# A change to a kernel

A Trainium2 kernel in raw Bass. Each change is traced through the code before it is run; then its result is given, and at the end why.

## The inputs

The reference program's inputs, by name, type and shape:

~~~text
x: float32 [3125, 256]
src: int32 [50000]
dst: int32 [50000]
edge_type_16: int32 [50000]
edge_weight1: float32 [50000, 1]
L0_gnn_w1: float32 [16, 128, 2, 2]
L0_gnn_loop_w1: float32 [256, 256]
L0_gnn_b1: float32 [256]
L0_gnn_w2: float32 [16, 128, 2, 2]
L0_gnn_loop_w2: float32 [256, 256]
L0_gnn_b2: float32 [256]
L0_ffn_Wr: float32 [256, 8]
L0_ffn_br: float32 [8]
L0_ffn_W1: float32 [8, 256, 256]
L0_ffn_b1: float32 [8, 256]
L0_ffn_g1: float32 [8, 256]
L0_ffn_be1: float32 [8, 256]
L0_ffn_m1: float32 [8, 256]
L0_ffn_v1: float32 [8, 256]
L0_ffn_W2: float32 [8, 256, 256]
L0_ffn_b2: float32 [8, 256]
L0_ffn_g2: float32 [8, 256]
L0_ffn_be2: float32 [8, 256]
L0_ffn_m2: float32 [8, 256]
L0_ffn_v2: float32 [8, 256]
L0_ffn_Wo: float32 [8, 256, 256]
L0_ffn_bo: float32 [8, 256]
L1_gnn_W1: float32 [256, 256]
L1_gnn_b1: float32 [256]
L1_gnn_W2: float32 [256, 256]
L1_gnn_att_src: float32 [256]
L1_gnn_att_dst: float32 [256]
L1_gnn_b2: float32 [256]
L1_ffn_Wr: float32 [256, 8]
L1_ffn_br: float32 [8]
L1_ffn_W1: float32 [8, 256, 512]
L1_ffn_b1: float32 [8, 512]
L1_ffn_W2: float32 [8, 512, 256]
L1_ffn_b2: float32 [8, 256]
L1_ffn_gamma: float32 [256]
L1_ffn_beta: float32 [256]
L2_gnn_W_self: float32 [256, 256]
L2_gnn_W_neigh: float32 [256, 256]
L2_ffn_Wg: float32 [256, 8]
L2_ffn_bg: float32 [8]
L2_ffn_W1: float32 [8, 256, 1024]
L2_ffn_b1: float32 [8, 1024]
L2_ffn_W2: float32 [8, 1024, 256]
L2_ffn_b2: float32 [8, 256]
L3_gnn_W1: float32 [256, 256]
L3_gnn_a1_src: float32 [4, 64]
L3_gnn_a1_dst: float32 [4, 64]
L3_gnn_b1: float32 [256]
L3_gnn_ln_g: float32 [256]
L3_gnn_ln_b: float32 [256]
L3_gnn_W2: float32 [256, 256]
L3_gnn_a2_src: float32 [1, 256]
L3_gnn_a2_dst: float32 [1, 256]
L3_gnn_b2: float32 [256]
L3_ffn_attention_mask: float32 [8, 1, 1, 256]
L3_ffn_wr: float32 [256, 1]
L3_ffn_br: float32 [1]
L3_ffn_w1: float32 [256, 1024]
L3_ffn_b1: float32 [1024]
L3_ffn_w2: float32 [1024, 256]
L3_ffn_b2: float32 [256]
~~~

## The kernel

This version passes the check below. Parts that the changes do not touch are left out, as marked.

~~~python
from contextlib import ExitStack
import numpy as np
import concourse.bass as bass
from concourse import mybir
ALU = mybir.AluOpType
ACT = mybir.ActivationFunctionType
AX = mybir.AxisListType.X
F32 = mybir.dt.float32
BF16 = mybir.dt.bfloat16
I32 = mybir.dt.int32
U32 = mybir.dt.uint32
P = 128
D = 256
DC = D // P
N = 3125
NPT = 125
NT = N // NPT
# ... lines 18 to 26 left out
UN = 5
# ... lines 28 to 30 left out
TB = 256
# ... lines 32 to 36 left out
        self.eng, self.sem, self.n = eng, sem, 0
# ... lines 38 to 41 left out
def hold(eng, sem, count):
    eng.wait_ge(sem, count)
    eng.sem_inc(Net.passed[eng.engine], 1)
def start(eng, *sems):
    for sem in sems:
        eng.sem_inc(sem, 1)
def ahead(eng, sem, count):
    hold(eng, sem, count + 1)
class LoopChain:
    def __init__(self, eng, sem, i, per):
        self.eng, self.sem, self.i, self.per, self.n = eng, sem, i, per, 0
    def __call__(self, ins):
        ins.then_inc(self.sem, 1)
        self.n += 1
        hold(self.eng, self.sem, self.i * self.per + self.n)
    def all(self, steps):
        for ins in steps:
            ins.then_inc(self.sem, 1)
        self.n += len(steps)
        hold(self.eng, self.sem, self.i * self.per + self.n)
    def end(self):
        assert self.n == self.per, f"this loop's body makes {self.n} steps, not {self.per}"
# ... lines 64 to 77 left out
    def sem(self, name):
        self.sems.append(self.ctx.enter_context(self.nc.semaphore(f"{self.tag}_{name}")))
        return self.sems[-1]
# ... lines 81 to 93 left out
def setup(K):
    nc = K.nc
    with Phase(nc, "setup") as ph:
# ... lines 97 to 106 left out
        def _(dve):
# ... lines 108 to 114 left out
            dve.tensor_scalar(K.ident[:, :], K.row_f[:, :], K.col_f[:, 0:1], None, ALU.is_equal).then_inc(consts, 1)
# ... lines 116 to 124 left out
def sort_edges(K, rec, addr):
    nc = K.nc
    with Phase(nc, "sort") as ph:
# ... lines 128 to 170 left out
        def _(dve):
# ... lines 172 to 197 left out
            with dve.Fori(0, NT) as b:
                turn = LoopChain(dve, lstep, b, 5)
# ... lines 200 to 204 left out
                turn.end()
# ... lines 206 to 214 left out
            with dve.Fori(0, NT) as b:
                turn = LoopChain(dve, lstep2, b, 2)
# ... lines 217 to 219 left out
                turn.end()
# ... lines 221 to 239 left out
def edge_rows(K):
    nc = K.nc
    CB = KT // 4
    with Phase(nc, "edge_rows") as ph:
# ... lines 244 to 270 left out
        def _(pe):
            pe.wait_ge(taken, 4)
            pe.wait_ge(step, 4)
            for i, rows in enumerate((src_p, K.slot_dst)):
                for c in range(4):
                    pe.transpose(K.ps[0:CB, i * 4 + c, 0:P], rows[:, c * CB:(c + 1) * CB], K.ident[:, :]).then_inc(turned, 1)
# ... lines 277 to 287 left out
def relation_tables(K, tag, w_name, loop_name, pre, pre_steps, norm, scatter=None):
    nc = K.nc
    U = 14
    with Phase(nc, tag) as ph:
        loaded, prep, dchain = ph.sem("loaded"), ph.sem("prep"), ph.sem("dchain")
        s_pre, s_tr, s_xt, s_mm = ph.sem("pre"), ph.sem("tr"), ph.sem("xt"), ph.sem("mm")
# ... lines 294 to 300 left out
        xin, xt = ph.sb("xin", [P, UN, D]), ph.sb("xt", [P, UN, DC, P])
        stage = ph.sb("stage", [P, UN, R, DC, P])
        stats, mv = ph.sb("stats", [P, UN, 6]), ph.sb("mv", [P, UN, 2])
        s_var, s_rstd, s_free = ph.sem("var"), ph.sem("rstd"), ph.sem("free")
        if scatter is not None:
# ... lines 306 to 310 left out
        ps_t = [K.ps[:, 0, 0:D], K.ps[:, 1, 0:D]]
        banks = [2, 3, 4, 5]
        @block.sync
        def _(sp):
# ... lines 315 to 331 left out
            if scatter is not None:
# ... lines 333 to 335 left out
        def _(dve):
# ... lines 337 to 353 left out
            with dve.Fori(0, NT // UN) as it:
                turn = LoopChain(dve, dchain, it, pre_steps)
                if norm:
                    row_stats(turn, dve, stats, mv, [K.x[:, it * UN + u, :] for u in range(UN)])
                    dve.tensor_scalar(mv[:, :, 1], mv[:, :, 1], LN_EPS, None, ALU.add).then_inc(s_var, 1)
                    hold(dve, s_rstd, it + 1)
                    turn(dve.reciprocal(mv[:, :, 1], mv[:, :, 1]))
                for u in range(UN):
                    pre(dve, turn, it * UN + u, u, xin[:, u, :], mv, bias).then_inc(s_pre, 1)
                for u in range(UN):
                    t = it * UN + u
                    ahead(dve, s_free, it)
                    for q in (1, 3, 5, 7, 8):
                        ahead(dve, s_mm, t * NQ + q + 1)
# ... lines 368 to 374 left out
                turn.end()
        @block.scalar
        def _(act):
            start(act, s_xt, ev_act)
            with act.Fori(0, NT // UN) as it:
                if norm:
                    hold(act, s_var, it + 1)
                    act.sqrt(mv[:, :, 1], mv[:, :, 1]).then_inc(s_rstd, 1)
                for u in range(UN):
                    t = it * UN + u
                    hold(act, s_tr, t + 1)
                    if u == 0:
                        ahead(act, s_mm, it * (UN * NQ))
                    act.copy(xt[:, u, :, :], ps_t[u % 2].rearrange("p (c f) -> p c f", c=DC)).then_inc(s_xt, 1)
                    if u == 0:
                        ahead(act, s_free, it)
                    for q in (0, 2, 4, 6):
                        ahead(act, s_mm, t * NQ + q + 1)
# ... lines 393 to 395 left out
        if scatter is not None:
# ... lines 397 to 415 left out
        def _(pe):
            start(pe, s_mm)
            pe.wait_ge(prep, 7 + DC)
            pe.wait_ge(loaded, 64)
            with pe.Fori(0, NT // UN) as it:
                for u in range(UN):
                    t = it * UN + u
                    hold(pe, s_pre, t + 1)
                    ahead(pe, s_xt, t)
                    for c in range(DC):
                        mm = pe.transpose(ps_t[u % 2][:, c * P:(c + 1) * P], xin[:, u, c * P:(c + 1) * P], K.ident[:, :])
                    mm.then_inc(s_tr, 1)
                    ahead(pe, s_xt, t + 1)
                    for q in range(NQ - 1):
# ... lines 430 to 434 left out
                        pe.matmul(K.ps[:, banks[q % 4], :], xt[:, u, c, :],
                                  diag[:, c, rg * 4:rg * 4 + 4, :].rearrange("p r f -> p (r f)"),
                                  start=True, stop=True).then_inc(s_mm, 1)
                    for c in range(DC):
                        mm = pe.matmul(K.ps[:, 6, 0:D], xt[:, u, c, :], w_loop[:, c, :], start=c == 0, stop=c == DC - 1)
                    mm.then_inc(s_mm, 1)
def edge_sum(K, tag, table, rows, weights, count=False, heads=0):
# ... lines 442 to 445 left out
    W = heads * (D // heads + 1) if heads else D
    TCOLS = TW if heads else D
    with Phase(nc, tag) as ph:
        zeroed, s_idx, s_hot, s_mm, s_acc = (ph.sem(n) for n in ("zeroed", "idx", "hot", "mm", "acc"))
# ... lines 450 to 459 left out
        def _(act):
            with act.Fori(0, NG // RING) as it:
                for b in range(RING):
                    g = it * RING + b
                    hold(act, s_mm, (g + 1) * G)
                    act.copy(ring_idx[:, b, :], rows[:, bass.ds(g * G, G)]).then_inc(s_idx, 1)
        @block.gpsimd
        def _(pool):
            if count:
                pool.memset(one_b[:, :], 1.0).then_inc(s_one, 1)
            with pool.Fori(0, NG // RING) as it:
                for b in range(RING):
                    g = it * RING + b
                    hold(pool, s_idx, g + 1)
                    hold(pool, s_mm, (g + 1) * G)
# ... lines 475 to 478 left out
        def one_hot(dve, it, b):
            g = it * RING + b
            hold(dve, s_mm, (g + 1) * G)
            if heads > 1:
                hold(dve, gathered[b], (it + 1) * (16 * G))
            for u in range(G):
                k = g * G + u
                dst = K.slot_dst[:, bass.ds(k, 1)]
                if weights is None or heads > 1:
                    ins = dve.tensor_scalar(hot[:, b, u, :], K.row_f[:, :], dst, None, ALU.is_equal)
                else:
                    w = weights[:, bass.ds(k, 1), 0] if heads else weights[:, bass.ds(k, 1)]
                    ins = dve.tensor_scalar(hot[:, b, u, :], K.row_f[:, :], dst, w, ALU.is_equal, ALU.mult)
                ins.then_inc(s_hot, 1)
                if heads > 1:
                    wide = weights[:, bass.ds(k, 1), :].rearrange("p a h -> p (a h)").unsqueeze(2).to_broadcast([P, heads, W // heads])
                    dve.tensor_tensor(heads_of(msg[:, b, u, :], heads), heads_of(rows_in[:, b, u, :], heads), wide,
                                      ALU.mult).then_inc(s_hot, 1)
                if count:
                    dve.tensor_scalar(hot_b[:, b, u, :], K.row_b[:, :], dst, None, ALU.is_equal).then_inc(s_hot, 1)
        def add(dve, it, b):
            g = it * RING + b
            for q in range(GP):
                n = g * GP + q
                bank = (b * GP + q) % BANKS
                tile = nc.values_load(K.tile_of[0:1, bass.ds(g * G + q * PAIR, 1)], engines=[dve.engine], min_val=0,
                                      max_val=NT - 1, skip_runtime_bounds_check_because="it counts NT - 1 comparisons")
                hold(dve, s_mm, n * PAIR + PAIR + SLOTS)
                hold(dve, s_acc, n + BANKS)
                dve.tensor_tensor(K.acc[:, tile, 0:W], K.acc[:, tile, 0:W], K.ps[:, bank, 0:W], ALU.add).then_inc(s_acc, 1)
                if count:
                    hold(dve, s_deg, n + BANKS)
                    dve.tensor_tensor(K.degree[:, bass.ds(tile, 1)], K.degree[:, bass.ds(tile, 1)],
                                      K.ps[:, bank, D:D + 1], ALU.add).then_inc(s_deg, 1)
        @block.vector
        def _(dve):
            dve.sem_inc(s_acc, BANKS)
            dve.sem_inc(s_deg, BANKS)
            if not heads:
                dve.memset(K.acc[:, :, :], 0.0).then_inc(zeroed, 1)
                if count:
                    dve.memset(K.degree[:, :], 0.0).then_inc(zeroed, 1)
                dve.wait_ge(zeroed, 2 if count else 1)
            with dve.Fori(0, NG // RING) as it:
                ahead = 2 if heads > 1 else RING
                for b in range(RING + ahead):
                    if b < RING:
                        one_hot(dve, it, b)
                    if b >= ahead:
                        add(dve, it, b - ahead)
        @block.tensor
        def _(pe):
            pe.sem_inc(s_mm, SLOTS)
            if count:
                pe.wait_ge(s_one, 1)
            with pe.Fori(0, NG // RING) as it:
                for b in range(RING):
                    g = it * RING + b
                    hold(pe, gathered[b], (it + 1) * (16 * G))
                    hold(pe, s_hot, (g + 1) * (G * per))
                    for q in range(GP):
                        n = g * GP + q
                        bank = (b * GP + q) % BANKS
                        hold(pe, s_acc, n + 1)
                        if count:
                            hold(pe, s_deg, n + 1)
                        for i in range(PAIR):
                            u = q * PAIR + i
                            mm = pe.matmul(K.ps[:, bank, 0:W], hot[:, b, u, :], msg[:, b, u, 0:W],
                                           start=i == 0, stop=i == PAIR - 1)
                            if not count:
                                mm.then_inc(s_mm, 1)
                        for i in range(PAIR if count else 0):
                            u = q * PAIR + i
                            pe.matmul(K.ps[:, bank, D:D + 1], hot_b[:, b, u, :], one_b[:, :], start=i == 0,
                                      stop=i == PAIR - 1, skip_group_check=True).then_inc(s_mm, 1)
def node_pass(K, tag, w_names, vectors, pre, pre_steps, norm=None, post=None, post_steps=0, act_post=None,
              table=None, keep_xt=False, keep_xn=False, batch_post=None, batch_steps=0, gate_cols=0, gates_exp=True,
              ones_cols=None):
    nc = K.nc
# ... lines 559 to 565 stand in the diff
        w_sb = ph.sb("w", [P, DC, max(wide, 1)])
        vec = {n: ph.sb(f"vec_{n}", [P, c]) for n, c in vectors}
        xin, xt = ph.sb("xin", [P, UN, D]), ph.sb("xt", [P, UN, DC, P])
        stats, mv = ph.sb("stats", [P, UN, 6]), ph.sb("mv", [P, UN, 2])
        tools = Net()
        tools.vec, tools.mv, tools.ph, tools.xin = vec, mv, ph, xin
        tools.s_exp, tools.s_sum = s_exp, ph.sem("sum")
        tools.work = ph.sb("work", [P, UN, D])
        tools.work2 = ph.sb("work2", [P, UN, 64])
        tools.small = ph.sb("small", [P, UN, 4])
        block = ph.block()
        n_loads = (len(w_names) + len(vectors)) * 16
        ps_t = [K.ps[:, 0, 0:D], K.ps[:, 1, 0:D]]
        ps_y = [K.ps[:, 2 + u, :] for u in range(UN)]
        has_post, has_act, products = post is not None, act_post is not None, bool(w_names)
        @block.sync
        def _(sp):
            for n, name in enumerate(w_names):
                cols = wide // len(w_names)
                with nc.allow_non_contiguous_dma(reason="a weight vector by partitions"):
                    sp.dma_start(w_sb[:, :, n * cols:(n + 1) * cols],
                                 K.inp[name].rearrange("(c p) n -> p c n", p=P)).then_inc(loaded, 16)
            for name, c in vectors:
                v = K.inp[name]
                v = v.rearrange("h f -> (h f)") if len(v.shape) == 2 else v
                sp.dma_start(vec[name][:, :], v.partition_broadcast(P)).then_inc(loaded, 16)
            if table is not None:
                rows, ready = table
                if ones_cols is not None:
                    sp.wait_ge(s_ones, 1)
                with sp.Fori(0, NT // UN) as it:
                    if has_post:
                        ahead(sp, s_post, (it + 1) * UN)
                    if has_act:
                        ahead(sp, s_apost, (it + 1) * UN)
                    sp.dma_start(rows[bass.ds(it * (UN * P), UN * P), :].rearrange("(t p) f -> p t f", p=P),
                                 ready(it)).then_inc(s_stored, 16)
                sp.wait_ge(s_stored, NT // UN * 16)
        @block.vector
        def _(dve):
            start(dve, s_post)
            if ones_cols is not None:
# ... lines 608 to 625 stand in the diff
                        ahead(dve, s_mm, it * UN + u + 1)
                        post(dve, turn, it * UN + u, u, ps_y[u], tools).then_inc(s_post, 1)
                if batch_post is not None:
# ... lines 629 to 634 stand in the diff
            with act.Fori(0, NT // UN) as it:
                if norm is not None:
                    hold(act, s_var, it + 1)
                    act.sqrt(mv[:, :, 1], mv[:, :, 1]).then_inc(s_rstd, 1)
                for u in range(UN):
                    t = it * UN + u
                    hold(act, s_tr, t + 1)
                    if u == 0:
                        if products:
                            ahead(act, s_mm, it * UN)
                        if keep_xt:
                            ahead(act, s_kept, it * (UN * 2 if keep_xn else UN))
                    act.copy(xt[:, u, :, :], ps_t[u % 2].rearrange("p (c f) -> p c f", c=DC)).then_inc(s_xt, 1)
                if has_act:
                    for u in range(UN):
                        ahead(act, *((s_post, it * UN + u + 1) if has_post else (s_mm, it * UN + u + 1)))
                        act_post(act, it * UN + u, u, ps_y[u], tools).then_inc(s_apost, 1)
                if batch_post is not None and gates_exp:
                    hold(act, tools.s_sum, it + 1)
                    act.activation(tools.work2[:, :, 0:gate_cols], tools.work2[:, :, 0:gate_cols], ACT.Exp).then_inc(s_exp, 1)
        if keep_xt or keep_xn:
            @block.gpsimd
            def _(pool):
                start(pool, s_kept)
                with pool.Fori(0, NT // UN) as it:
                    for u in range(UN):
                        t = it * UN + u
                        if keep_xn:
                            hold(pool, s_pre, t + 1)
                            pool.tensor_copy(K.aux[:, t, :], xin[:, u, :]).then_inc(s_kept, 1)
                        if keep_xt:
                            ahead(pool, s_xt, t + 1)
                            pool.tensor_copy(K.xt[:, :, bass.ds(t * P, P)], xt[:, u, :, :]).then_inc(s_kept, 1)
        @block.tensor
        def _(pe):
            start(pe, s_mm)
            if n_loads:
                pe.wait_ge(loaded, n_loads)
            with pe.Fori(0, NT // UN) as it:
                for u in range(UN + 1):
                    if u < UN:
                        t = it * UN + u
                        hold(pe, s_pre, t + 1)
                        ahead(pe, s_xt, t - 1 if u > 1 else it * UN)
                        for c in range(DC):
                            mm = pe.transpose(ps_t[u % 2][:, c * P:(c + 1) * P], xin[:, u, c * P:(c + 1) * P], K.ident[:, :])
                        mm.then_inc(s_tr, 1)
                    if u > 0 and products:
                        v = u - 1
                        ahead(pe, s_xt, it * UN + v + 1)
                        if v == 0:
                            if has_post:
                                ahead(pe, s_post, it * UN)
                            if has_act:
                                ahead(pe, s_apost, it * UN)
                            if batch_post is not None:
                                ahead(pe, s_post, it)
                        for c in range(DC):
                            mm = pe.matmul(ps_y[v][:, 0:wide], xt[:, v, c, :], w_sb[:, c, :], start=c == 0, stop=c == DC - 1)
                        mm.then_inc(s_mm, 1)
def normed(K):
    def pre(dve, turn, t, u, xin, tools):
        return dve.tensor_scalar(xin, K.x[:, t, :], tools.mv[:, u, 0:1], tools.mv[:, u, 1:2], ALU.subtract, ALU.mult)
    return pre
def softmax_gates(K, bias_name, cols):
    def batch(dve, turn, it, ps, tools):
        logits = tools.work2[:, :, 0:cols]
        top = tools.small[:, :, 0]
        b = tools.vec[bias_name][:, :].unsqueeze(1).to_broadcast([P, UN, cols])
        turn(dve.tensor_tensor(logits, ps, b, ALU.add))
        turn(dve.tensor_reduce(top, logits, AX, ALU.max))
        dve.tensor_tensor(logits, logits, top.unsqueeze(2).to_broadcast([P, UN, cols]), ALU.subtract).then_inc(tools.s_sum, 1)
        hold(dve, tools.s_exp, it + 1)
        turn(dve.tensor_reduce(top, logits, AX, ALU.add))
        turn(dve.reciprocal(top, top))
        return dve.tensor_tensor(K.gate[:, bass.ds(it * UN, UN), :], logits, top.unsqueeze(2).to_broadcast([P, UN, cols]), ALU.mult)
    return batch
def dense_experts(K, tag):
    nc = K.nc
    NE = 8
    CH = UN * P
    HF = CH // 2
    with Phase(nc, tag) as ph:
        consts, prep, turned = ph.sem("consts"), ph.sem("prep"), ph.sem("turned")
        w_in = [ph.sem("w_in0"), ph.sem("w_in1")]
        s_one, s_h1, s_two, s_h2, s_out, s_add = (ph.sem(n) for n in ("one", "h1", "two", "h2", "out", "add"))
        s_gt, s_gc, s_go, s_fin, s_root = (ph.sem(n) for n in ("gt", "gc", "go", "fin", "root"))
        w1, w2, wo = (ph.sb(n, [P, 2, DC, D]) for n in ("w1", "w2", "wo"))
        bo = ph.sb("bo", [NE, D])
        raw = ph.sb("raw", [P, P])
        raw2 = ph.sb("raw2", [32, P])
        cst = ph.sb("cst", [P, 10, NE, DC])
        h1 = ph.sb("h1", [P, 2, DC, HF])
        h2 = ph.sb("h2", [P, DC, CH])
        gate_t, gate_c, s_copied = ph.sb("gate_t", [NE, 2, P]), ph.sb("gate_c", [P, NE]), ph.sem("copied")
        block = ph.block()
        ES = NE * DC
        order = ["b1", "g1", "be1", "m1", "v1", "b2", "g2", "be2", "m2", "v2"]
        B = {n: cst[:, i, :, :] for i, n in enumerate(order)}
        ps_one = [[K.ps[:, 0, 0:HF], K.ps[:, 1, 0:HF]], [K.ps[:, 2, 0:HF], K.ps[:, 3, 0:HF]]]
        ps_two = [[K.ps[:, 4, 0:HF], K.ps[:, 5, 0:HF]], [K.ps[:, 6, 0:HF], K.ps[:, 7, 0:HF]]]
        ps_out = [K.ps[:, 2, 0:D], K.ps[:, 3, 0:D]]
        NCH = NT // UN
        @block.sync
        def _(sp):
            for i, n in enumerate(order):
                rows = K.inp[f"L0_ffn_{n}"].rearrange("e (c p) -> (e c) p", p=P)
                dst = raw[i * ES:(i + 1) * ES, :] if i < 8 else raw2[(i - 8) * ES:(i - 7) * ES, :]
                sp.dma_start(dst, rows).then_inc(consts, 16)
            sp.dma_start(bo[:, :], K.inp["L0_ffn_bo"]).then_inc(consts, 16)
            with sp.Fori(0, NE // 2) as eo:
                for b in range(2):
                    ahead(sp, s_out, eo * (2 * NT) if b == 0 else eo * (2 * NT))
                    for name, w in (("W1", w1), ("W2", w2), ("Wo", wo)):
                        sp.dma_start(w[:, b, :, :], K.inp[f"L0_ffn_{name}"][bass.ds(eo * 2 + b, 1), :, :].rearrange(
                            "a (c p) n -> p (a c) n", p=P)).then_inc(w_in[b], 16)
        @block.vector
        def _(dve):
            start(dve, s_add, s_gc, s_fin)
            link = Chain(dve, prep)
            dve.wait_ge(turned, 2)
            flat = cst[:, :, :, :].rearrange("p a e c -> p (a e c)")
            link(dve.tensor_copy(flat[:, 0:8 * ES], K.ps[:, 0, 0:P]))
            link(dve.tensor_copy(flat[:, 8 * ES:10 * ES], K.ps[:, 1, 0:2 * ES]))
            for g, b, be, m, v in (("g1", "b1", "be1", "m1", "v1"), ("g2", "b2", "be2", "m2", "v2")):
                link(dve.tensor_scalar(B[v], B[v], 1e-3, None, ALU.add))
            dve.wait_ge(s_root, 2)
            for g, b, be, m, v in (("g1", "b1", "be1", "m1", "v1"), ("g2", "b2", "be2", "m2", "v2")):
                link(dve.reciprocal(B[v], B[v]))
                link(dve.tensor_tensor(B[g], B[g], B[v], ALU.mult))
                link(dve.tensor_tensor(B[b], B[b], B[m], ALU.subtract))
                link(dve.tensor_tensor(B[b], B[b], B[g], ALU.mult))
                link(dve.tensor_tensor(B[be], B[be], B[b], ALU.add))
            with dve.Fori(0, NE) as e:
                with dve.Fori(0, NCH) as ch:
                    n = e * NT + ch * UN
                    for u in range(UN):
                        t = ch * UN + u
                        ahead(dve, s_out, n + u + 1)
                        dve.scalar_tensor_tensor(out=K.x[:, t, :], in0=ps_out[u % 2],
                                                 scalar=K.gate[:, t, bass.ds(e, 1)],
                                                 in1=K.x[:, t, :], op0=ALU.mult, op1=ALU.add).then_inc(s_add, 1)
            with dve.Fori(0, NT) as t:
# ... lines 778 to 806 left out
        def _(pe):
            start(pe, s_two, s_out, s_gt)
            pe.wait_ge(consts, 11 * 16)
            pe.transpose(K.ps[:, 0, 0:P], raw[:, :], K.ident[:, :]).then_inc(turned, 1)
            pe.transpose(K.ps[:, 1, 0:32], raw2[:, :], K.ident[0:32, 0:32]).then_inc(turned, 1)
            pe.wait_ge(prep, 2)
            with pe.Fori(0, NE // 2) as eo:
                for b in range(2):
                    hold(pe, w_in[b], (eo + 1) * 48)
                    with pe.Fori(0, NCH) as ch:
# ... lines 817 to 819 left out
                        for h in range(2):
                            if h == 1:
                                ahead(pe, s_add, m)
                            for oc in range(DC):
                                for c in range(DC):
                                    mm = pe.matmul(ps_one[h][oc], w1[:, b, c, oc * P:(oc + 1) * P],
                                                   K.xt[:, c, bass.ds(ch * CH + h * HF, HF)], start=c == 0, stop=c == DC - 1)
# ... lines 827 to 844 left out
            with pe.Fori(0, NT) as t:
                ahead(pe, s_gc, t)
                hold(pe, s_copied, t + 1)
                pe.transpose(K.ps[0:NE, 0, 0:P], gate_c[:, :], K.ident[:, :]).then_inc(s_gt, 1)
# ... lines 849 to 873 left out
def edge_weights(K, tag, heads, self_tiles):
# ... lines 875 to 878 left out
    NE = KT // GE
# ... lines 880 to 883 left out
    with Phase(nc, tag) as ph:
# ... lines 885 to 887 left out
        s_hot2, s_back, s_logit, s_exp, mchain = (ph.sem(n) for n in ("hot2", "back", "logit", "exp", "mchain"))
# ... lines 889 to 990 left out
        def _(dve):
# ... lines 992 to 999 left out
            with dve.Fori(0, NE // 2) as it:
                turn = LoopChain(dve, lchain, it, 2 * (1 + 2 * (GE // SB) + 2))
# ... lines 1002 to 1040 left out
                turn.end()
            dve.wait_ge(s_red, NE * BK + 2)
            with dve.Fori(0, NT // MU) as it:
                turn = LoopChain(dve, mchain, it, 3 * MU)
# ... lines 1045 to 1050 left out
                turn.end()
# ... lines 1052 to 1066 left out
            with dve.Fori(0, NE // 2) as it:
                turn = LoopChain(dve, lchain2, it, 4)
# ... lines 1069 to 1080 left out
                turn.end()
        @block.tensor
        def _(pe):
# ... lines 1084 to 1087 left out
            with pe.Fori(0, NE // 2) as it:
# ... lines 1089 to 1101 left out
                for b in range(2):
# ... lines 1103 to 1105 left out
                    for j in range(GE // QB):
                        for h in range(H):
# ... lines 1108 to 1110 left out
                            for i in range(QB):
# ... lines 1112 to 1114 left out
                                mm = pe.matmul(bank[:, i * P:(i + 1) * P], ring_e[:, b, u, h:h + 1].to_broadcast([P, P]),
                                               K.ident[:, :], start=False, stop=True)
# ... lines 1117 to 1128 left out
def finish_attention(K, tag, heads, bias_name, relu=False, to_aux=False):
# ... lines 1130 to 1196 left out
def wide_experts(K, tag, turns, pairs, HC, act, load, target):
# ... lines 1198 to 1201 left out
    with Phase(nc, tag) as ph:
# ... lines 1203 to 1251 left out
        def _(pe):
            start(pe, s_out)
            with pe.Fori(0, turns) as eo:
                for b in range(pairs):
                    hold(pe, w_in[b], (eo + 1) * 64)
                    with pe.Fori(0, NCH) as ch:
                        n = ((eo * pairs + b) * NCH + ch) * (HC * 2)
                        m = (eo * pairs + b) * NT + ch * UN
                        for hc in range(HC):
                            for half in range(2):
# ... lines 1262 to 1264 left out
                                for c in range(DC):
                                    mm = pe.matmul(ps_one[q % 4], w1[:, b, c, hc * P:(hc + 1) * P],
                                                   K.xt[:, c, bass.ds(ch * CH + half * HF, HF)], start=c == 0, stop=c == DC - 1)
# ... lines 1268 to 1275 left out
def route_tokens(K, tag):
    nc = K.nc
    NE = 8
    NS = NB_X * TB
    with Phase(nc, tag) as ph:
# ... lines 1281 to 1310 left out
        def _(dve):
# ... lines 1312 to 1328 left out
            wide = [P, NT, NE]
            link(dve.tensor_tensor(incl[:, :, :], incl[:, :, :], tot[:, :, :], ALU.subtract))
            link(dve.tensor_tensor(incl[:, :, :], incl[:, :, :], first[:, :].unsqueeze(1).to_broadcast(wide), ALU.add))
# ... lines 1332 to 1347 left out
            for i in range(2):
                link(dve.tensor_tensor(tmp[:, :, :], slot[:, :, :], s12[:, i, :].unsqueeze(2).to_broadcast(wide), ALU.is_equal))
# ... lines 1350 to 1378 left out
def sorted_experts(K, tag, load, act, HC):
    nc = K.nc
    QT = TB // P
    with Phase(nc, tag) as ph:
        w_in = [ph.sem(f"w_in{b}") for b in range(2)]
        s_tr, s_xt, s_one, s_h, s_out, s_y, s_free = (ph.sem(n) for n in ("tr", "xt", "one", "h", "out", "y", "free"))
# ... lines 1385 to 1387 left out
        xs, xt = ph.sb("xs", [P, 2, QT, D]), ph.sb("xt", [P, 2, DC, TB])
        h, y = ph.sb("h", [P, 2, HC, TB]), ph.sb("y", [P, 2, QT, D])
        block = ph.block()
        ps_t = K.ps[:, 0:DC, 0:TB]
# ... lines 1392 to 1408 left out
        def _(pe):
            pe.sem_inc(s_out, 2 * QT)
            with pe.Fori(0, NB_X // 2) as it:
                for b in range(2):
                    n = it * 2 + b
                    hold(pe, w_in[b], (it + 1) * 80)
                    hold(pe, s_xt, n + 1)
                    for q in range(QT):
                        for c in range(DC):
                            mm = pe.transpose(ps_t[:, c, q * P:(q + 1) * P], xs[:, b, q, c * P:(c + 1) * P], K.ident[:, :])
                    mm.then_inc(s_tr, 1)
                    hold(pe, s_xt, n + 2)
                    for hc in range(HC):
                        hold(pe, s_h, n * HC + hc + 1)
                        for c in range(DC):
                            mm = pe.matmul(ps_one[hc % 4], w1[:, b, c, hc * P:(hc + 1) * P], xt[:, b, c, :],
# ... lines 1425 to 1434 left out
        def _(sc):
            sc.sem_inc(s_xt, 1)
            sc.sem_inc(s_h, 4)
            with sc.Fori(0, NB_X // 2) as it:
                for b in range(2):
                    n = it * 2 + b
                    hold(sc, s_tr, n + 1)
                    hold(sc, s_out, (n + 1) * QT)
                    sc.copy(xt[:, b, :, :], ps_t).then_inc(s_xt, 1)
# ... lines 1444 to 1468 left out
def combine_experts(K, tag):
    nc = K.nc
    with Phase(nc, tag) as ph:
# ... lines 1472 to 1487 left out
        def _(dve):
            dve.sem_inc(s_add, 1)
            with dve.Fori(0, NT // UN) as it:
                turn = LoopChain(dve, lchain, it, 2)
# ... lines 1492 to 1497 left out
                turn.end()
def route_two(K, tag):
    nc = K.nc
    NE, CAP = 8, float(-(-N * 5 // (4 * 8)))
    with Phase(nc, tag) as ph:
# ... lines 1503 to 1526 left out
        def _(dve):
            link = Chain(dve, step)
            real = K.xt[:, :, :].rearrange("p c (t n) -> p c t n", n=P)[:, :, :, 0:NPT]
# ... lines 1530 to 1554 left out
def add_normed(K, tag, gamma_name, beta_name):
    nc = K.nc
    with Phase(nc, tag) as ph:
        loaded, chain, s_var, s_rstd = (ph.sem(n) for n in ("loaded", "chain", "var", "rstd"))
# ... lines 1559 to 1566 left out
        def _(sc):
            with sc.Fori(0, NT // UN) as it:
                hold(sc, s_var, it + 1)
                sc.sqrt(mv[:, :, 1], mv[:, :, 1]).then_inc(s_rstd, 1)
        @block.vector
        def _(dve):
            dve.wait_ge(loaded, 32)
            with dve.Fori(0, NT // UN) as it:
                turn = LoopChain(dve, chain, it, 2 * UN + 1 + 4)
                row_stats(turn, dve, stats, mv, [K.aux[:, it * UN + u, :] for u in range(UN)])
                dve.tensor_scalar(mv[:, :, 1], mv[:, :, 1], LN_EPS, None, ALU.add).then_inc(s_var, 1)
                hold(dve, s_rstd, it + 1)
                turn(dve.reciprocal(mv[:, :, 1], mv[:, :, 1]))
                rows = K.aux[:, bass.ds(it * UN, UN), :]
                wide = [P, UN, D]
                turn(dve.tensor_tensor(rows, rows, mv[:, :, 0].unsqueeze(2).to_broadcast(wide), ALU.subtract))
                turn(dve.tensor_tensor(rows, rows, mv[:, :, 1].unsqueeze(2).to_broadcast(wide), ALU.mult))
                turn(dve.tensor_tensor(rows, rows, gamma[:, :].unsqueeze(1).to_broadcast(wide), ALU.mult))
                x_rows = K.x[:, bass.ds(it * UN, UN), :]
                turn(dve.tensor_tensor(x_rows, x_rows, rows, ALU.add))
                turn.end()
            dve.tensor_tensor(K.x[:, :, :], K.x[:, :, :], beta[:, :].unsqueeze(1).to_broadcast([P, NT, D]), ALU.add)
def top_two_gates(K, bias_name, cols):
    def batch(dve, turn, it, ps, tools):
        logits, best, marked = (tools.work2[:, :, i * 8:i * 8 + 8] for i in range(3))
        top = tools.small[:, :, 0]
        wide = [P, UN, cols]
        b = tools.vec[bias_name][:, :].unsqueeze(1).to_broadcast(wide)
# ... lines 1595 to 1601 left out
        dve.tensor_tensor(logits, logits, top.unsqueeze(2).to_broadcast(wide), ALU.subtract).then_inc(tools.s_sum, 1)
        hold(dve, tools.s_exp, it + 1)
        turn(dve.scalar_tensor_tensor(out=logits, in0=marked, scalar=-BIG, in1=logits, op0=ALU.is_equal, op1=ALU.mult))
        turn(dve.tensor_reduce(top, logits, AX, ALU.add))
        turn(dve.reciprocal(top, top))
        return dve.tensor_tensor(K.gate[:, bass.ds(it * UN, UN), :], logits, top.unsqueeze(2).to_broadcast(wide), ALU.mult)
    return batch, 6 + 2 * UN
def largest_gates(K, tag, count):
    nc = K.nc
    with Phase(nc, tag) as ph:
# ... lines 1612 to 1629 left out
        def _(dve):
            link = Chain(dve, step)
            wide = [P, NT, NPT]
            eye = K.ident[:, 0:NPT].unsqueeze(1).to_broadcast(wide)
            dve.tensor_tensor(diag[:, :, :], eye, K.token_w[:, :].unsqueeze(2).to_broadcast(wide), ALU.mult).then_inc(s_diag, 1)
# ... lines 1635 to 1641 left out
            with dve.Fori(0, NT) as t:
                turn = LoopChain(dve, lchain, t, 3)
# ... lines 1644 to 1649 left out
                turn.end()
# ... lines 1651 to 1663 left out
def build(nc, inp, out, upto=99):
    K = Net()
    K.nc, K.inp = nc, inp
    ctx = ExitStack()
    with ctx:
# ... lines 1669 to 1673 left out
        K.ps = ctx.enter_context(nc.psum_tensor("ps", [P, 8, 512], F32))
        K.x = sb("x_nodes", [P, NT, D])
        K.acc = sb("acc", [P, NT, TW])
        K.loop_out = K.aux = sb("aux", [P, NT, D])
        K.row_f, K.row_b = sb("row_f", [P, P]), sb("row_b", [P, P], BF16)
        K.col_f = sb("col_f", [P, 1])
        K.ident, K.ident_b = sb("ident", [P, P]), sb("ident_b", [P, P], BF16)
        K.before, K.ones = sb("before", [P, P]), sb("ones", [P, P])
        K.tile_of, K.rel_row, K.src_row = (sb(n, [P, KT], I32) for n in ("tile_of", "rel_row", "src_row"))
        K.slot_dst, K.slot_w = sb("slot_dst", [P, KT]), sb("slot_w", [P, KT])
        K.degree = sb("degree", [P, NT])
        K.rec_dram = nc.dram_tensor("rec_dram", [KT * P + EC, 4], F32).ap()
        K.rel_table = nc.dram_tensor("rel_table", [NPAD, R, D], F32).ap()
        K.node_table = nc.dram_tensor("node_table", [NPAD, D], F32).ap()
        K.att_table = nc.dram_tensor("att_table", [NPAD, TW], F32).ap()
        K.dinv = sb("dinv", [P, NT])
        K.pair_rows = nc.dram_tensor("pair_rows", [2, KT, P], BF16).ap()
        rel_rows = K.rel_table.rearrange("n r f -> (n r) f")
        setup(K)
        def pre_norm(dve, turn, t, u, xin, mv, bias):
            return dve.tensor_scalar(xin, K.x[:, t, :], mv[:, u, 0:1], mv[:, u, 1:2], ALU.subtract, ALU.mult)
        def pre_hidden(dve, turn, t, u, xin, mv, bias):
            turn(dve.tensor_tensor(xin, K.acc[:, t, 0:D], bias[:, :], ALU.add))
            turn(dve.tensor_tensor(xin, xin, K.loop_out[:, t, :], ALU.add))
            return dve.tensor_scalar(xin, xin, 0.0, None, ALU.max)
# ... lines 1699 to 1703 left out
        K.src_tile, K.tile_f = sb("src_tile", [P, KT]), sb("tile_f", [P, KT])
        K.in_tile = sb("in_tile", [NT, KT], BF16)
# ... lines 1706 to 1710 left out
        if upto >= 1:
            K.xt = sb("xt_nodes", [P, DC, NPAD])
            K.gate = sb("gate", [P, NT, 8])
            node_pass(K, "prep0", ["L0_ffn_Wr"], [("L0_ffn_br", 8)], normed(K), 0, norm=lambda t: K.x[:, t, :],
                      keep_xt=True, batch_post=softmax_gates(K, "L0_ffn_br", 8), batch_steps=4, gate_cols=8)
            dense_experts(K, "experts0")
        if upto >= 2:
# ... lines 1718 to 1726 left out
            node_pass(K, "gcn", ["L1_gnn_W1"], [], normed(K), 0, norm=lambda t: K.x[:, t, :], post=scaled,
                      table=(K.node_table, aux_rows))
            edge_sum(K, "sum3", K.node_table, K.src_row, None)
            def gcn_out(dve, turn, t, u, xin, tools):
                turn(dve.tensor_tensor(xin, K.acc[:, t, 0:D], K.aux[:, t, :], ALU.add))
                turn(dve.scalar_tensor_tensor(out=xin, in0=xin, scalar=K.dinv[:, bass.ds(t, 1)],
                                              in1=tools.vec["L1_gnn_b1"][:, :], op0=ALU.mult, op1=ALU.add))
                return dve.tensor_scalar(xin, xin, 0.0, None, ALU.max)
            post, act_post, n = attention_rows(K, 1, "L1_gnn_att_src", "L1_gnn_att_dst")
            node_pass(K, "gat1", ["L1_gnn_W2"], [("L1_gnn_b1", D), ("L1_gnn_att_src", D), ("L1_gnn_att_dst", D)],
                      gcn_out, 2, post=post, post_steps=n, act_post=act_post, table=(K.att_table, acc_rows),
# ... lines 1738 to 1741 left out
        if upto >= 3:
            K.pick = sb("pick", [P, 2], I32)
            node_pass(K, "prep1", [], [], normed(K), 0, norm=lambda t: K.x[:, t, :], keep_xt=True, keep_xn=True)
# ... lines 1745 to 1755 left out
        if upto >= 4:
# ... lines 1757 to 1765 left out
            node_pass(K, "sage", ["L2_gnn_W_neigh", "L2_gnn_W_self"], [], normed(K), 0, norm=lambda t: K.x[:, t, :],
                      post=max_k, post_steps=2 + MAXK // 4, table=(K.node_table, aux_rows))
            edge_sum(K, "sum4", K.node_table, K.src_row, None)
            add_mean(K, "res2")
        if upto >= 5:
# ... lines 1771 to 1781 left out
            node_pass(K, "prep2", ["L2_ffn_Wg"], [("L2_ffn_bg", 8)], normed(K), 0, norm=lambda t: K.x[:, t, :],
                      keep_xn=True, batch_post=gates, batch_steps=n, gate_cols=8)
# ... lines 1784 to 1786 left out
        if upto >= 6:
            LOOPED = 1250 // NPT
            post, act_post, n = attention_rows(K, 4, "L3_gnn_a1_src", "L3_gnn_a1_dst")
            node_pass(K, "gat2", ["L3_gnn_W1"], [("L3_gnn_a1_src", D), ("L3_gnn_a1_dst", D)], normed(K), 0,
                      norm=lambda t: K.x[:, t, :], post=post, post_steps=n, act_post=act_post, table=(K.att_table, acc_rows),
# ... lines 1792 to 1795 left out
            def mid_norm(dve, turn, t, u, xin, tools):
                turn(dve.tensor_scalar(xin, K.aux[:, t, :], tools.mv[:, u, 0:1], tools.mv[:, u, 1:2], ALU.subtract, ALU.mult))
                turn(dve.tensor_tensor(xin, xin, tools.vec["L3_gnn_ln_g"][:, :], ALU.mult))
                turn(dve.tensor_tensor(xin, xin, tools.vec["L3_gnn_ln_b"][:, :], ALU.add))
                return dve.tensor_scalar(xin, xin, 0.0, None, ALU.max)
            post, act_post, n = attention_rows(K, 1, "L3_gnn_a2_src", "L3_gnn_a2_dst")
            node_pass(K, "gat3", ["L3_gnn_W2"], [(f"L3_gnn_{v}", D) for v in ("ln_g", "ln_b", "a2_src", "a2_dst")],
                      mid_norm, 3, norm=lambda t: K.aux[:, t, :], post=post, post_steps=n, act_post=act_post,
# ... lines 1804 to 1807 left out
        if upto >= 7:
# ... lines 1809 to 1817 left out
            node_pass(K, "prep3", ["L3_ffn_wr"], [("L3_ffn_br", 1)], normed(K), 0, norm=lambda t: K.x[:, t, :],
                      keep_xt=True, keep_xn=True, batch_post=token_weights, gate_cols=1, gates_exp=False)
# ... lines 1820 to 1839 left out
~~~

## The check

Each version is built for the chip and then run in the instruction-level simulator with its race detector on. The run must end, and the outputs must be finite and agree with the reference within bounds. A version can fail by a data race, a semaphore race, a deadlock, NaN or inf, wrong values, a read of memory that it has not written, or a refusal by the build. The simulator fills memory that was never written with NaN and refuses most reads of bytes that still belong to an earlier tile.

## Change 1, to the kernel above

~~~diff
--- before.py
+++ after.py
@@ -559,7 +559,7 @@
     wide = D * len(w_names) if w_names and not gate_cols else gate_cols
     with Phase(nc, tag) as ph:
         loaded, s_stored = ph.sem("loaded"), ph.sem("stored")
-        dchain, s_var, s_rstd = ph.sem("dchain"), ph.sem("var"), ph.sem("rstd")
+        dchain, bchain, s_var, s_rstd = ph.sem("dchain"), ph.sem("bchain"), ph.sem("var"), ph.sem("rstd")
         s_pre, s_tr, s_xt, s_mm = ph.sem("pre"), ph.sem("tr"), ph.sem("xt"), ph.sem("mm")
         s_ones = ph.sem("ones")
         s_post, s_apost, s_kept, s_exp = ph.sem("post"), ph.sem("apost"), ph.sem("kept"), ph.sem("exp")
@@ -608,18 +608,22 @@
                 dve.memset(ones_cols, 1.0).then_inc(s_ones, 1)
             if n_loads:
                 dve.wait_ge(loaded, n_loads)
-            with dve.Fori(0, NT // UN) as it:
-                turn = LoopChain(dve, dchain, it,
-                                 pre_steps * UN + (2 * UN + 1) * (norm is not None) + post_steps * UN + batch_steps)
+            def front(it):
+                turn = LoopChain(dve, dchain, it, pre_steps * UN + (2 * UN + 1) * (norm is not None))
                 if norm is not None:
                     row_stats(turn, dve, stats, mv, [norm(it * UN + u) for u in range(UN)])
                     dve.tensor_scalar(mv[:, :, 1], mv[:, :, 1], LN_EPS, None, ALU.add).then_inc(s_var, 1)
                     hold(dve, s_rstd, it + 1)
                     turn(dve.reciprocal(mv[:, :, 1], mv[:, :, 1]))
+                if not isinstance(it, int):
+                    hold(dve, s_tr, it * UN)
+                if keep_xn:
+                    ahead(dve, s_kept, it * (UN * 2 if keep_xt else UN))
                 for u in range(UN):
-                    if keep_xn and u == 0:
-                        ahead(dve, s_kept, it * (UN * 2 if keep_xt else UN))
                     pre(dve, turn, it * UN + u, u, xin[:, u, :], tools).then_inc(s_pre, 1)
+                turn.end()
+            def back(it):
+                turn = LoopChain(dve, bchain, it, post_steps * UN + batch_steps)
                 if has_post:
                     ahead(dve, s_post, it * UN)
                     for u in range(UN):
@@ -629,6 +633,11 @@
                     ahead(dve, s_mm, it * UN + UN)
                     batch_post(dve, turn, it, K.ps[:, 2:2 + UN, 0:gate_cols], tools).then_inc(s_post, 1)
                 turn.end()
+            front(0)
+            with dve.Fori(1, NT // UN) as it:
+                front(it)
+                back(it - 1)
+            back(NT // UN - 1)
         @block.scalar
         def _(act):
             start(act, s_xt, s_apost)
~~~

### Trace

1. The hunks in order.
 - Hunk 1: adds a semaphore `bchain` beside `dchain` in every `node_pass` phase.
 - Hunk 2: splits the DVE loop body. `front(it)` holds statistics, sqrt handshake and `pre`; it touches `stats`, `mv`, `xin`, `dchain`, `s_var`, `s_rstd`, `s_pre`, and newly waits on `s_tr`. `back(it)` starts with a `LoopChain` on `bchain` and the post part (`s_post`, banks 2 to 6).
 - Hunk 3: the schedule becomes `front(0)`, a loop over 1..4 of `front(it)` then `back(it - 1)`, and `back(4)`. The ACT, Pool and PE programs are not altered.

2. Trips: NT = 3125 / 125 = 25 and UN = 5, so 5 trips. DVE order is F0, F1, B0, F2, B1, F3, B2, F4, B3, B4. Every front and back runs once per index.

3. Chain counts. Does each `LoopChain` still meet its assertion in `end`? For `prep0`, `pre_steps` is 0 and `norm` is given, so `dchain` has per = 2*5+1 = 11. The call `row_stats(turn, ...)` with five rows accounts for 2*UN = 10; its body is left out, but `add_normed` budgets `2 * UN + 1 + 4` around the same call, one reciprocal and four printed turns, which confirms the 10. The reciprocal is the 11th. The back has per = 0 + 4, and `softmax_gates` makes four `turn` calls: the add, the max, the sum and the reciprocal. The subtract counts on `s_sum`, and the last product goes to `s_post`. Front waits run to 11, 22, up to 55 and back waits to 4, 8, up to 20, each on its own semaphore. The counts close.

4. Legality of the integer trips. `front(0)` gives `K.x[:, 0, :]` and a `LoopChain` with i = 0; `back(4)` gives `bass.ds(20, 5)` into `K.gate`, whose middle dimension is 25. In the loop, `it - 1` is 0..3. Indices stay in range, and no operand moves to another engine or memory.

5. First trip of `prep0`, whose arguments are `norm=...`, `keep_xt=True`, `batch_post=softmax_gates(...)`, with `gates_exp` at its default True and no `post` or `act_post`. F0: the add increments `s_var` to 1. ACT, at `hold(act, s_var, it + 1)` with it = 0, passes, runs `sqrt` and sets `s_rstd` to 1. DVE passes `hold(dve, s_rstd, it + 1)` = 1, takes the reciprocal, skips the `s_tr` hold since `it` is an int, and five `pre` steps bring `s_pre` to 5.

6. PE on trip 0: does it progress far enough? `hold(pe, s_pre, t + 1)` asks for 1..5, and all are there. `ahead(pe, s_xt, ...)` starts from the 1 that ACT gives by `start(act, s_xt, s_apost)`. The five transpose pairs bring `s_tr` to 5, each released by an ACT copy where needed. At v = 0, `ahead(pe, s_post, it)` needs 1, which `start(dve, s_post)` supplied. The products bring `s_mm` to 1 + 5 = 6.

7. ACT on trip 0: copies for u = 0..4 need `s_tr` 1..5; at u = 0 `ahead(act, s_mm, 0)` needs 1 and `ahead(act, s_kept, 0)` needs 1, both given by the starts. `s_xt` reaches 6. `has_act` is false. Then `if batch_post is not None and gates_exp:` is taken, and ACT stands at `hold(act, tools.s_sum, 1)`.

8. Who raises `s_sum`? The only increment in this phase is in `softmax_gates`: `dve.tensor_tensor(logits, logits, ..., ALU.subtract).then_inc(tools.s_sum, 1)`. It runs inside `batch_post`, which now sits in `back(it)`. For index 0 that is B0, which DVE issues after F1.

9. DVE in F1: `row_stats` runs with it = 1; then the add raises `s_var` to 2, and `hold(dve, s_rstd, it + 1)` asks for `s_rstd` >= 2. The only increment of `s_rstd` is ACT's `sqrt`, once per ACT trip, at the head of the body. The second one belongs to ACT trip 1, which ACT reaches only after the `Exp` at the end of trip 0.

10. Can ACT pass the Exp wait by any other path? Its program is one stream: the wait stands ahead of the trip-1 `sqrt`, and the Trainium skill states that each engine has its own instruction stream and program counter, and that the ScalarE queue is strict FIFO. Thus ACT waits for `s_sum` >= 1 from B0, DVE waits for `s_rstd` >= 2 before B0, and the two waits form a cycle. No start credit exists on either semaphore: `start(act, s_xt, s_apost)` and `start(dve, s_post)` name neither. In the version before, the batch of trip 0 came before the statistics of trip 1, so this cycle did not exist.

11. Could another engine break it? PE on trip 1 holds at `s_pre` >= 6, which F1 would give after the reciprocal. Pool on trip 0 copies five `xt` tiles under `keep_xt`, then at trip 1 needs `ahead(pool, s_xt, 6)` = 7, while `s_xt` is 6. Sync has no table here and only its loads. None touches `s_sum` or `s_rstd`, so all engines end up blocked.

12. Could a race show up in F1 before the stall? F1's statistics overwrite `stats` and `mv` after F0's `pre` steps, which read `mv` as scalars on the same engine. F0's reciprocal finished under its `turn` hold before `pre`. The Trainium skill's measured warning concerns a read after a write left unwaited, and does not clear this direction. The body of `row_stats` is left out, so its inner waits cannot be read. ACT's trip-0 `sqrt` on `mv` is ordered by the DVE hold on `s_rstd` = 1. The new write of `xin` comes after the blocked hold and is not reached; there the added `hold(dve, s_tr, it * UN)` = 5 would cover the transposes of trip 0. No conflict appears in the printed lines.

13. Earlier phases: `setup`, sorting and the relation tables do not call `node_pass` in the printed lines, and `prep0` is the first printed call. Lines 1706 to 1710 are left out; nothing rests on them.

14. Other calls, briefly. `gat2` and `gat3` have `norm` with `post` and `act_post`: ACT trip 0 waits `ahead(act, s_post, 1)` = 2, raised in B0, while F1 again waits for `s_rstd` = 2, the same cycle. `prep2` passes `gates` with `gates_exp` at its default, so ACT trip 0 again waits for a batch that now follows F1. `prep1`, with no back work, and `prep3`, with `gates_exp=False`, escape it, but come after `prep0`.

15. Weighing. The cycle in `prep0` between `hold(dve, s_rstd, 2)` and `hold(act, tools.s_sum, 1)` depends on no timing and is met on every schedule in DVE's second front. The possible race of step 12 is not supported by the printed lines. The forecast is a deadlock in `prep0`.

Verdict before the run: it deadlocks (chance of passing: 2 in 100).

### Result

The version deadlocked.

~~~text
DeadlockException: Deadlock detected!
simulate(): machine quiescent with 5 timeline(s) still parked — deadlock:
  Core 0: DVE waits for ACT, ACT waits for DVE.
  The program has branches, so an instruction said to be still to come may never run.
  Core 0: DVE is stuck at I-4328 (EventSemaphore, just before kernel.py:617): prep0_rstd (Sem184) is 1 and must be >= 2. ACT I-4414 (Activation, kernel.py:647) adds 1 on each pass of its loop, and ACT is stuck in that loop at I-4447.
  Core 0: ACT is stuck at I-4447 (EventSemaphore, just before kernel.py:663): prep0_sum (Sem194) is 0 and must be >= 1. DVE I-4361 (TensorTensor, kernel.py:715) would add 1, but comes 18 instructions after I-4328, where DVE is stuck; 1 more instruction would add to it.
  Core 0: PE is stuck at I-4534 (EventSemaphore, just before kernel.py:689): prep0_pre (Sem185) is 5 and must be >= 6. DVE I-4336 (TensorScalarPtr, kernel.py:706) would add 1, but comes 5 instructions after I-4328, where DVE is stuck; 4 more instructions would add to it.
  Core 0: SP is stuck at I-4611 (EventSemaphore, just before kernel.py:75): barrier_Pool_Activation_PE_DVE_SP_release (Sem97) is 0 and must be >= 1. PL I-4614 (EventSemaphore) would add 4, but comes 24 instructions after I-4464, where PL is stuck; 63 more instructions would add to it.
  Core 0: PL is stuck at I-4464 (EventSemaphore, just before kernel.py:676): prep0_xt (Sem187) is 6 and must be >= 7. ACT I-4425 (TensorCopy, kernel.py:656) adds 1 on each pass of its loop, and ACT is stuck in that loop at I-4447; 4 more instructions would add to it.
~~~

## Trying a fix

Step 10 found this cycle: DVE parked on prep0_rstd 1 of 2, ACT on prep0_sum 0 of 1. ACT's next `sqrt` must precede its `act_post` and `Exp` but follow its current copies, since later copies need products that wait for `s_apost`. This also cures step 14's phases.

~~~diff
--- before.py
+++ after.py
@@ -642,8 +642,9 @@
         def _(act):
             start(act, s_xt, s_apost)
-            with act.Fori(0, NT // UN) as it:
+            def root(it):
                 if norm is not None:
                     hold(act, s_var, it + 1)
                     act.sqrt(mv[:, :, 1], mv[:, :, 1]).then_inc(s_rstd, 1)
+            def take(it):
                 for u in range(UN):
                     t = it * UN + u
@@ -655,4 +656,5 @@
                             ahead(act, s_kept, it * (UN * 2 if keep_xn else UN))
                     act.copy(xt[:, u, :, :], ps_t[u % 2].rearrange("p (c f) -> p c f", c=DC)).then_inc(s_xt, 1)
+            def finish(it):
                 if has_act:
                     for u in range(UN):
@@ -662,4 +664,11 @@
                     hold(act, tools.s_sum, it + 1)
                     act.activation(tools.work2[:, :, 0:gate_cols], tools.work2[:, :, 0:gate_cols], ACT.Exp).then_inc(s_exp, 1)
+            root(0)
+            take(0)
+            with act.Fori(1, NT // UN) as it:
+                root(it)
+                finish(it - 1)
+                take(it)
+            finish(NT // UN - 1)
         if keep_xt or keep_xn:
             @block.gpsimd
~~~

ACT now gives `s_rstd` 2 before it waits for `s_sum` 1, so DVE can end its second front and reach the first back. Each root, copy group and finish still runs five times, and the copies of a trip order the `pre` reads of `mv` before the next `sqrt`. The main risk is a second fault: a left-out post that uses `tools.xin` as scratch would likely clash with the next trip's rows. That leaves the forecast favourable but not certain. Chance of passing: 66 in 100.

The patched version passed the check.

The run confirms that moving the next `sqrt` ahead of the trip's `finish` ends the cycle; no chip ran it. The patch cures it and keeps the DVE pipeline, though a trip's copies still wait for the previous `finish`. That `sqrt` "must [...] follow its current copies" is false: `s_var` needs no copy of that trip. `prep0` has no `act_post`; there `s_post` gates the products. The forecast's clash over `tools.xin` guessed at left-out lines; the check found none.

## Why change 1 failed

The rule comes from the code: each engine runs one stream, so a wait blocks every later increment of that stream. The kernel before finished each batch, and with it ACT's `Exp`, before the next statistics asked for a root. The patch also leaves PE alone, because `finish(it - 1)` comes before `take(it)`, whose later copies need transposes behind PE's wait for the previous back.

A chip would hang too, by the skill's unsatisfiable semaphore waits; not run there.

The trace in hindsight. Steps 8 to 10 decide it, and they hold. The counts of steps 5, 7 and 11 are borne out by the message. It also settles that `prep0` is reached and is the first phase to stall, which step 13 could not see past left-out lines. Steps 3 and 12 rest partly on the unseen body of `row_stats`, and step 14 on the unseen definition of `gates` for `prep2`. The cycles that step 14 names for `gat2`, `gat3` and `prep2` were never run unpatched; the pass of the patched version shows only that no fault remained for the check to find.

To carry over. When one engine's loop is software-pipelined, check the order of every engine that both feeds its front and waits on its back. Where such a stream waits on a back before it feeds a front that now comes ahead of that back, either the feed moves before the wait or the part of the front that it feeds goes back behind that back; a stream without that order, as PE's here with `finish(it - 1)` before `take(it)`, can stay if the new order of the other streams closes no cycle through it. Run trip 1's front against trip 0's back on each stream, PE's interleaving included.
